# A change to a kernel

A Trainium2 kernel in Tile for eight cores. Each change is traced through the code before it is run; then its result is given, and at the end why.

## The inputs

From the reference program:

~~~python
kernel_name = 'mk_cond_seq_d2_seqx_r2_1871d7'
~~~

The reference program's inputs, by name, type and shape, before any split over the cores:

~~~text
x: bfloat16 [8, 512, 576]
cond_1152: bfloat16 [8, 576]
L0_cond_W_qkv: bfloat16 [576, 1728]
L0_cond_b_qkv: bfloat16 [1728]
L0_cond_W_proj: bfloat16 [576, 576]
L0_cond_b_proj: bfloat16 [576]
L0_cond_W_fc1: bfloat16 [576, 2304]
L0_cond_b_fc1: bfloat16 [2304]
L0_cond_W_fc2: bfloat16 [2304, 576]
L0_cond_b_fc2: bfloat16 [576]
L0_cond_W_ada: bfloat16 [576, 3456]
L0_cond_b_ada: bfloat16 [3456]
L1_cond_P: bfloat16 [576, 64]
L1_cond_W: bfloat16 [2016, 576]
L1_cond_b: bfloat16 [2016]
~~~

## The kernel

This version passes the check below.

~~~python
import numpy as np
import concourse.bass as bass
from concourse import mybir
from concourse.libnrt import (
    PhysicalAddress,
    get_dma_mask_from_physical,
    logical_to_physical_core_id,
)
BF = mybir.dt.bfloat16
F32 = mybir.dt.float32
U32 = mybir.dt.uint32
ALU = mybir.AluOpType
ACT = mybir.ActivationFunctionType
L, C, H, D, FF, R = 512, 576, 16, 36, 2304, 64
NV = 2016
EPS = 1e-6
def input_shard_spec():
    return {
        "x": (("core_a", "core_b", "hbm"), None, None),
        "L1_cond_W": (("core_a", "core_b", "hbm"), None),
        "L1_cond_b": (("core_a", "core_b", "hbm"),),
    }
def _kw(j):
    return 128 if j < 4 else 64
def _kb(j):
    return 128 if j < 4 else 65
def kernel(tc, ins, outs):
    nc = tc.nc
    V, S, G, T = nc.vector, nc.scalar, nc.gpsimd, nc.tensor
    x, c = ins["x"], ins["cond_1152"]
    out = outs[0]
    eye = np.eye(128, dtype=np.float32)
    iu = np.triu(np.ones((64, 64), np.float32), 1)
    consts = np.zeros((128, 256), np.float32)
    consts[:, :128] = eye
    consts[:64, 128:192] = iu
    consts[:64, 192:256] = iu + 0.5 * np.eye(64)
    consts_d = nc.inline_tensor(consts.astype(mybir.dt.np(BF)), "consts_f")
    offs = np.array([[64 + b * NV + i * 63 - i * (i - 1) // 2 - i - 1 for b in range(8)] for i in range(64)], np.uint32)
    offs_d = nc.inline_tensor(offs, "offs_c")
    TAGS = {"hT": "a", "x3T": "a", "Wqkv": "h", "W2": "h", "W1": "i", "gath2": "i", "qkd": "j", "gath0": "j",
            "WadaA": "k", "gath1": "k", "xh": "l", "xh2": "l", "WLT": "lt", "mrow": "lt", "x3": "b", "oT": "b", "ob": "o2", "va": "o2"}
    ET = mybir.EngineType
    with (
        tc.sbuf_pool(name="w", bufs=1) as wp,
        tc.sbuf_pool(name="s2", bufs=2) as s2,
        tc.sbuf_pool(name="qr", bufs=2) as qp,
        tc.psum_pool(name="pa", bufs=2) as pa,
        tc.psum_pool(name="pb", bufs=1) as pb,
        tc.psum_pool(name="pm", bufs=3) as pmm,
        tc.tile_pool(name="dr", bufs=1, space=bass.MemoryType.DRAM) as dp,
    ):
        def wt(shape, dt, name):
            return wp.tile(shape, dt, name=name, tag=TAGS.get(name, name))
        def halves(ap):
            return ap.rearrange("p (n c) -> p n c", n=2)
        region = tc.manual_schedule(engines={ET.PE, ET.Activation, ET.DVE, ET.Pool})
        region.__enter__()
        region_sp = tc.manual_schedule(engines={ET.SP})
        region_sp.__enter__()
        xt = wt([128, 4, C], BF, "xt")
        call = wt([8, C], BF, "call")
        conb = wt([128, 256], BF, "conb")
        con = wt([128, 256], F32, "con")
        off_a = wt([64, 8], U32, "off_a")
        off_s = wt([64, 1], U32, "off_s")
        WadaA = wt([128, 5, 2 * C], BF, "WadaA")
        WadaS = wt([128, 5, 288], BF, "WadaS")
        Wqkv = wt([128, 5, 3 * C], BF, "Wqkv")
        Wpr = wt([128, 5, C], BF, "Wpr")
        b2b = wt([128, C], BF, "b2b")
        P = wt([128, 5, R], BF, "P")
        WL = wt([126, 2, C], BF, "WL")
        WLT = wt([128, 5, 252], BF, "WLT")
        def load_w(t, w, b, c0, c1, o, eng):
            n = c1 - c0
            eng.dma_start(out=t[:, 0:4, o:o + n], in_=w[0:512, c0:c1].rearrange("(k p) c -> p k c", p=128))
            eng.dma_start(out=t[0:64, 4, o:o + n], in_=w[512:576, c0:c1])
            eng.dma_start(out=t[64:65, 4, o:o + n], in_=b[c0:c1].rearrange("(o c) -> o c", o=1))
        wada, bada = ins["L0_cond_W_ada"], ins["L0_cond_b_ada"]
        wqkv, bqkv = ins["L0_cond_W_qkv"], ins["L0_cond_b_qkv"]
        Pd = ins["L1_cond_P"]
        nc.scalar.dma_start(out=call[:], in_=c[:, :])
        nc.scalar.dma_start(out=conb[:], in_=consts_d[:, :])
        nc.scalar.dma_start(out=P[:, 0:4, :], in_=Pd[0:512, :].rearrange("(k p) c -> p k c", p=128))
        nc.scalar.dma_start(out=P[0:64, 4, :], in_=Pd[512:576, :])
        pid = nc.scalar.partition_id()
        for t0, t1 in ((0, 1), (1, 2), (2, 4)):
            nc.sync.dma_start(out=xt[:, t0:t1, :], in_=x[0, 128 * t0:128 * t1, :].rearrange("(t p) c -> p t c", p=128))
        for k in range(0, 4, 2):
            nc.sync.dma_start(out=WadaA[:, k:k + 2, :], in_=wada[k * 128:(k + 2) * 128, 0:2 * C].rearrange("(k p) c -> p k c", p=128))
        nc.sync.dma_start(out=WadaA[0:64, 4, :], in_=wada[512:576, 0:2 * C])
        nc.sync.dma_start(out=WadaA[64:65, 4, :], in_=bada[0:2 * C].rearrange("(o c) -> o c", o=1))
        load_w(Wqkv, wqkv, bqkv, 0, C, 0, nc.sync)
        load_w(Wqkv, wqkv, bqkv, C, 2 * C, C, nc.sync)
        pid_sp = nc.sync.partition_id()
        cs_ = bass.ds(pid_sp * 288 + 2 * C, 288)
        nc.sync.dma_start(out=WadaS[:, 0:4, :], in_=wada[0:512, cs_].rearrange("(k p) c -> p k c", p=128))
        nc.sync.dma_start(out=WadaS[0:64, 4, :], in_=wada[512:576, cs_])
        nc.sync.dma_start(out=WadaS[64:65, 4, :], in_=bada.rearrange("(o c) -> o c", o=1)[:, cs_])
        nc.sync.dma_start(out=WL[:], in_=ins["L1_cond_W"].rearrange("(t p) c -> p t c", p=126))
        nc.sync.dma_start(out=WLT[64:65, 4, :], in_=ins["L1_cond_b"].rearrange("(o c) -> o c", o=1))
        load_w(Wqkv, wqkv, bqkv, 2 * C, 3 * C, 2 * C, nc.sync)
        nc.sync.dma_start(out=off_a[:], in_=offs_d[:, :])
        ones_b = wt([128, 128], BF, "ones_b")
        G.memset(ones_b[:], 1.0)
        mhalf = wt([128, 4], F32, "mhalf")
        G.memset(mhalf[:], -0.5)
        warm = wt([128, 1], F32, "warm")
        S.activation(warm[:], mhalf[:, 0:1], ACT.Exp)
        pads = {}
        def pad(name, n=1, bufs=2, dt=F32):
            if name not in pads:
                pads[name] = [0, []]
                for b in range(bufs):
                    t = wp.tile([128, n, 128], dt, name="%s_%d" % (name, b))
                    G.memset(t[:], 0.0)
                    pads[name][1].append(t)
            e = pads[name]
            e[0] += 1
            return e[1][e[0] % len(e[1])]
        for nm, n, bufs, dt in (("Gram", 1, 1, F32), ("Gramh", 1, 1, BF), ("Wh", 2, 2, BF), ("t1h", 1, 1, BF), ("cth", 1, 1, BF)):
            pad(nm, n, bufs, dt)
        PT = wt([128, 640], F32, "PT")
        V.memset(PT[:], 0.0)
        zb = wt([128, 10], BF, "zb")
        V.memset(zb[:], 0.0)
        hT = wt([128, 5, L], BF, "hT")
        V.memset(hT[64:65, 4, :], 1.0)
        pcol = pb.tile([128, 5, 8], F32, name="pcol", tag="qr")
        V.memset(pcol[:, 4, :], 0.0)
        def dummy(n):
            for _ in range(n):
                wrm = pa.tile([128, 512], F32, name="wrm", tag="ss")
                T.matmul(wrm[:, 0:256], lhsT=ones_b[:], rhs=ones_b[:, None, :].broadcast_to([128, 2, 128]), start=True, stop=True)
        CP = 640
        st = wt([128, 8, 2, 6], F32, "st")
        mv = wt([128, 8, 2], F32, "mv")
        rs = wt([128, 8], F32, "rs")
        def ln_stats(src, t0, nt, sl):
            for t in range(t0, t0 + nt):
                for g in range(2):
                    V.bn_stats(st[:, sl + t, g, :], src[:, t, g * 288:(g + 1) * 288])
                V.bn_aggr(mv[:, sl + t, :], st[:, sl + t, :, :])
            a, b = sl + t0, sl + t0 + nt
            V.tensor_scalar(rs[:, a:b], mv[:, a:b, 1], EPS, None, ALU.add)
            G.tensor_tensor(rs[:, a:b], rs[:, a:b], mhalf[:, 0:nt], ALU.pow)
        def ln_norm(dst, src, t0, nt, sl):
            for t in range(t0, t0 + nt):
                V.tensor_scalar(dst[:, t, :], src[:, t, :], mv[:, sl + t, 0:1], rs[:, sl + t:sl + t + 1], ALU.subtract, ALU.mult)
        ada = wt([128, 6, 5], F32, "ada")
        def mod_T(dst, src, t0, nt, s_sc, s_sh, j):
            w = _kw(j)
            pt = pmm.tile([128, L], BF, name="ptr", tag="mm")
            for t in range(nt):
                T.transpose(pt[0:w, t * 128:(t + 1) * 128], src[:, t0 + t, j * 128:j * 128 + w], idb)
            d_ = dst[0:w, j, t0 * 128:(t0 + nt) * 128]
            def evac(on_act):
                if on_act:
                    S.activation(d_, pt[0:w, 0:nt * 128], ACT.Identity, scale=ada[0:w, s_sc, j:j + 1], bias=ada[0:w, s_sh, j:j + 1])
                else:
                    V.tensor_scalar(d_, pt[0:w, 0:nt * 128], ada[0:w, s_sc, j:j + 1], ada[0:w, s_sh, j:j + 1], ALU.mult, ALU.add)
            return evac
        idb = conb[:, 0:128]
        idf = con[:, 0:128]
        id64 = con[0:64, 0:64]
        mSU = con[0:64, 128:192]
        mN = con[0:64, 192:256]
        xh = wt([128, 4, C], BF, "xh")
        def q(t, i=0):
            return t[0:64, i, 0:64]
        def mmq(out, lt, li, rt, ri):
            T.matmul(out, lhsT=lt[:, li, :], rhs=rt[:, ri, 0:64], start=True, stop=True)
        def psq(name, n=1):
            return pb.tile([128, n, 64], F32, name=name, tag="qr")
        U = wt([128, 5, 128], BF, "U")
        UT = wt([64, C], BF, "UT")
        UTs = wt([128, C], BF, "UTs")
        Gf = wt([128, C], BF, "Gf")
        Ar = wt([64, 64], F32, "Ar")
        jk = wt([64, 64], F32, "jk")
        def qr_steps():
            pG = psq("pG")
            for j in range(5):
                T.matmul(pG[0:64, 0], lhsT=P[0:_kw(j), j, :], rhs=P[0:_kw(j), j, :], start=(j == 0), stop=(j == 4))
            Gm = pad("Gram")
            V.tensor_copy(q(Gm), pG[0:64, 0])
            Gh = pad("Gramh")
            V.tensor_copy(q(Gh), q(Gm))
            dg = wt([64, 1], F32, "dg")
            V.tensor_tensor_reduce(out=jk[:], in0=q(Gm), in1=id64, scale=1.0, scalar=0.0, op0=ALU.mult, op1=ALU.add, accum_out=dg[:])
            G.tensor_tensor(dg[:], dg[:], mhalf[0:64, 0:1], ALU.pow)
            yield
            pt = pb.tile([64, 640], BF, name="ppt", tag="qr")
            for j in range(5):
                w = _kw(j)
                T.transpose(pt[:, j * 128:j * 128 + w], P[0:w, j, :], idb[0:w, 0:w])
            S.activation(PT[0:64, 0:C], pt[:, 0:C], ACT.Copy)
            Wb = pad("Wh")
            V.tensor_scalar(q(Wb, 0), id64, dg[:], None, ALU.mult)
            V.tensor_scalar(q(Wb, 1), id64, dg[:], None, ALU.mult)
            yield
            NH, NF = 3, 3
            for it in range(NH + NF):
                h = "h" if it < NH else ""
                p1 = psq("p1")
                mmq(p1[:, 0], Gh if h else Gm, 0, Wb, 1)
                t1 = pad("t1" + h)
                V.tensor_copy(q(t1), p1[0:64, 0])
                yield
                p2 = psq("p2")
                mmq(p2[:, 0], Wb, 1, t1, 0)
                ct = pad("ct" + h)
                V.tensor_tensor(q(ct), p2[0:64, 0], mN, ALU.mult)
                yield
                pw = psq("pw", 2)
                mmq(pw[:, 0], ct, 0, Wb, 0)
                mmq(pw[:, 1], Wb, 0, ct, 0)
                Wn = pad("Wh" if it < NH - 1 else "Wb")
                V.scalar_tensor_tensor(Wn[0:64, :, 0:64], Wb[0:64, :, 0:64], 1.5, pw[0:64], ALU.mult, ALU.subtract)
                Wb = Wn
                yield
            Q1 = wt([64, 2, 64], F32, "Q1")
            pu = psq("pu", 6)
            T.matmul(pu[:, 5], lhsT=Wb[:, 1, :], rhs=PT[:, 0:64], start=True, stop=True)
            for j in range(5):
                T.matmul(pu[:, j], lhsT=PT[:, j * 128:(j + 1) * 128], rhs=Wb[:, 1, 0:64], start=True, stop=True)
            V.tensor_copy(Q1[:], pu[0:64, 0:6:5, :])
            V.tensor_copy(U[:, :, 0:64], pu[:, 0:5, :])
            yield
            put = pb.tile([128, 640], BF, name="put", tag="qr")
            for j in range(5):
                T.transpose(put[:, j * 128:(j + 1) * 128], U[:, j, :], idb)
            V.tensor_copy(UT[:], put[0:64, 0:C])
            VV = Q1
            NSW = 12
            d0 = wt([64, 1], F32, "d0")
            V.tensor_tensor_reduce(out=jk[:], in0=Q1[:, 0, :], in1=id64, scale=1.0, scalar=0.0, op0=ALU.mult, op1=ALU.add, accum_out=d0[:])
            d = d0
            for it in range(NSW + 1):
                sg = qp.tile([64, 1], F32, name="sg")
                V.tensor_scalar(sg[:], d[:], 0.0, 2.0, ALU.is_ge, ALU.mult)
                if it == NSW:
                    V.tensor_scalar(sg[:], sg[:], -1.0, None, ALU.add)
                    break
                u = qp.tile([64, 1], F32, name="u")
                V.scalar_tensor_tensor(u[:], sg[:], -1.0, d[:], ALU.add, ALU.add)
                Us, LT = pad("Us"), pad("LT")
                V.reciprocal(u[:], u[:])
                V.scalar_tensor_tensor(q(Us), VV[:, 0, :], u[:], mSU, ALU.mult, ALU.mult)
                G.tensor_tensor(q(LT), VV[:, 1, :], mSU, ALU.mult)
                yield 1.9
                pv2 = psq("pv2", 2)
                mmq(pv2[:, 0], LT, 0, Us, 0)
                mmq(pv2[:, 1], Us, 0, LT, 0)
                d = qp.tile([64, 1], F32, name="d")
                V.tensor_tensor_reduce(out=jk[:], in0=pv2[0:64, 0], in1=id64, scale=-1.0, scalar=d0[:], op0=ALU.mult, op1=ALU.add, accum_out=d[:])
                VV = qp.tile([64, 2, 64], F32, name="VV")
                V.tensor_tensor(VV[:], Q1[:], pv2[0:64], ALU.subtract)
            V.tensor_scalar(UTs[0:64, :], UT[:], sg[:], None, ALU.mult)
            Au = pad("Au", 1, 1)
            B, N, Zs = pad("B", 1, 1), pad("N", 1, 1), pad("Zs", 1, 1)
            EF = pad("EF", 2)
            N2 = pad("N2", 1, 1)
            SC = 2.0 ** -6
            V.scalar_tensor_tensor(q(Au), Ar[:], SC, mSU, ALU.mult, ALU.mult)
            yield 1.3
            pAT = pb.tile([128, 128], F32, name="pAT", tag="qr")
            T.transpose(pAT[:], Au[:, 0, :], idf)
            V.tensor_tensor(q(B), q(Au), pAT[0:64, 0:64], ALU.subtract)
            yield 1.3
            pN = psq("pN")
            mmq(pN[:, 0], B, 0, B, 0)
            V.tensor_copy(q(N), pN[0:64, 0])
            yield 1.3
            pN2 = psq("pN2")
            mmq(pN2[:, 0], N, 0, N, 0)
            V.tensor_copy(q(N2), pN2[0:64, 0])
            yield 1.3
            pN3 = psq("pN3")
            mmq(pN3[:, 0], N, 0, N2, 0)
            N3 = wt([64, 64], F32, "N3")
            V.tensor_copy(N3[:], pN3[0:64, 0])
            ev = wt([64, 64], F32, "ev")
            V.tensor_scalar(ev[:], N3[:], -1.0 / 720, None, ALU.mult)
            V.scalar_tensor_tensor(ev[:], q(N2), 1.0 / 24, ev[:], ALU.mult, ALU.add)
            V.scalar_tensor_tensor(ev[:], q(N), -0.5, ev[:], ALU.mult, ALU.add)
            V.scalar_tensor_tensor(q(Zs), N3[:], -1.0 / 5040, id64, ALU.mult, ALU.add)
            V.scalar_tensor_tensor(q(Zs), q(N2), 1.0 / 120, q(Zs), ALU.mult, ALU.add)
            V.scalar_tensor_tensor(q(Zs), q(N), -1.0 / 6, q(Zs), ALU.mult, ALU.add)
            yield 1.3
            pod = psq("pod")
            mmq(pod[:, 0], B, 0, Zs, 0)
            V.tensor_tensor(q(EF, 0), ev[:], pod[0:64, 0], ALU.subtract)
            V.tensor_tensor(q(EF, 1), ev[:], pod[0:64, 0], ALU.add)
            yield 1.3
            for it in range(6):
                pe = psq("pe", 2)
                mmq(pe[:, 0], EF, 1, EF, 0)
                mmq(pe[:, 1], EF, 0, EF, 1)
                E2 = pad("EF")
                V.scalar_tensor_tensor(E2[0:64, :, 0:64], EF[0:64, :, 0:64], 2.0, pe[0:64], ALU.mult, ALU.add)
                EF = E2
                yield 1.3
            Fs = pad("Fs", 1, 1, BF)
            V.tensor_copy(q(Fs), q(EF, 1))
            for n in range(2):
                cs = slice(n * 288, (n + 1) * 288)
                pg = pb.tile([128, 512], F32, name="pg", tag="qr")
                T.matmul(pg[:, 0:288], lhsT=Fs[:, 0, :], rhs=UTs[:, cs], start=True, stop=True)
                V.tensor_scalar(Gf[0:64, cs], pg[0:64, 0:288], sg[:], None, ALU.mult)
                yield 1.3
        qr_it = qr_steps()
        due = [0.0, 1.0]
        def qr(n=1):
            for _ in range(n):
                due[:] = [0.0, next(qr_it, None) or 1.0]
        def tick(us):
            due[0] += us
            if due[0] >= due[1]:
                qr()
        dummy(9)
        ln_stats(xt, 0, 1, 0)
        scT = wt([128, 5], BF, "scT")
        V.memset(scT[:], 1.0)
        scF = wt([128, 5, 8], F32, "scF")
        sce = wt([128, 5, 8], F32, "sce")
        scP = wt([128, 5, 2, 8], BF, "scP")
        for j in range(5):
            T.matmul(pcol[0:_kw(j), j, :], lhsT=call[:, j * 128:j * 128 + _kw(j)], rhs=idb[0:8, 0:8], start=True, stop=True)
        S.activation(sce[:], pcol[:], ACT.Exp, scale=-1.0)
        V.tensor_scalar(sce[:], sce[:], 1.0, None, ALU.add)
        V.reciprocal(sce[:], sce[:])
        V.tensor_tensor(scF[:], pcol[:], sce[:], ALU.mult)
        S.activation(scT[:, 0:4], scF[:, 0:4, bass.ds(pid, 1)].rearrange("p k o -> p (k o)"), ACT.Copy)
        S.activation(scT[0:64, 4:5], scF[0:64, 4, bass.ds(pid, 1)], ACT.Copy)
        V.tensor_copy(con[:], conb[:])
        qr()
        dummy(2)
        ln_stats(xt, 1, 1, 0)
        qr()
        dummy(2)
        G.tensor_copy(scP[:, :, 0, :], scF[:])
        G.tensor_tensor(scP[:, :, 1, :], scF[:], scP[:, :, 0, :], ALU.subtract)
        G.memset(scP[64:65, 4, 0, :], 1.0)
        G.memset(scP[64:65, 4, 1, :], 0.0)
        ln_stats(xt, 2, 2, 0)
        qr()
        dummy(2)
        qr()
        ln_norm(xh, xt, 0, 4, 0)
        pda = pmm.tile([128, 2, 5], F32, name="pada", tag="mm")
        T.matmul(pda[:].rearrange("p s j -> p (s j)"), lhsT=ones_b[:], rhs=zb[:], start=True, stop=False)
        for k in range(5):
            for s_ in range(2):
                for j in range(5):
                    w = _kw(j)
                    T.matmul(pda[0:w, s_, j:j + 1], lhsT=WadaA[0:_kb(k), k, s_ * C + j * 128:s_ * C + j * 128 + w],
                             rhs=scT[0:_kb(k), k:k + 1], start=False, stop=False)
            if k == 1:
                dummy(1)
                qr()
                mods = [mod_T(hT, xh, 0, 4, 1, 0, j) for j in range(1)]
            if k == 3:
                mods.append(mod_T(hT, xh, 0, 4, 1, 0, 1))
        T.matmul(pda[:].rearrange("p s j -> p (s j)"), lhsT=ones_b[:], rhs=zb[:], start=False, stop=True)
        V.tensor_copy(ada[:, 0, 0:4], pda[:, 0, 0:4])
        V.tensor_scalar(ada[:, 1, 0:4], pda[:, 1, 0:4], 1.0, None, ALU.add)
        V.tensor_copy(ada[0:64, 0, 4:5], pda[0:64, 0, 4:5])
        V.tensor_scalar(ada[0:64, 1, 4:5], pda[0:64, 1, 4:5], 1.0, None, ALU.add)
        for j in range(2):
            mods[j](j % 2 == 1)
        for nm, n, bufs in (("Wb", 2, 2), ("t1", 1, 1), ("ct", 1, 1)):
            pad(nm, n, bufs)
        for j in range(2, 5):
            mod_T(hT, xh, 0, 4, 1, 0, j)(j % 2 == 1)
        qkd = wt([128, 9, L], BF, "qkd")
        qkp = [wt([128, 8, L], BF, "qp"), wt([128, 8, L], BF, "kp")]
        nd = 0
        def qk_chunk(m, on_act):
            pq = pmm.tile([128, L], F32, name="pq", tag="mm")
            for k in range(5):
                T.matmul(pq[:], lhsT=Wqkv[0:_kb(k), k, m * 128:(m + 1) * 128], rhs=hT[0:_kb(k), k, :], start=(k == 0), stop=(k == 4))
                tick(0.3)
            if on_act:
                S.activation(qkd[:, m, :], pq[:], ACT.Copy)
            else:
                V.tensor_copy(qkd[:, m, :], pq[:])
            for sec in range(2):
                for h in range(H):
                    r0 = sec * C + 36 * h
                    a, b = max(r0, m * 128), min(r0 + 36, (m + 1) * 128)
                    if a < b:
                        p = 64 * (h % 2) + a - r0
                        eng = nc.sync if nonlocal_nd[0] % 3 else nc.gpsimd
                        nonlocal_nd[0] += 1
                        eng.dma_start(out=qkp[sec][p:p + b - a, h // 2, :], in_=qkd[a - m * 128:b - m * 128, m, :])
        nonlocal_nd = [0]
        va = wt([128, 4, H, 37], BF, "va")
        o = wt([128, 4, CP], BF, "o")
        def v_tile(t, n):
            pv = pmm.tile([128, 512], F32, name="pv", tag="mm")
            for k in range(5):
                T.matmul(pv[:, 0:288], lhsT=hT[0:_kb(k), k, t * 128:(t + 1) * 128],
                         rhs=Wqkv[0:_kb(k), k, 2 * C + n * 288:2 * C + (n + 1) * 288], start=(k == 0), stop=(k == 4))
            tick(0.7)
            V.tensor_copy(va[:, t, 8 * n:8 * n + 8, 0:36], pv[:, 0:288].rearrange("p (h d) -> p h d", d=36))
        qT, kT = qkp
        HQ = 256
        pTs = {}
        def scores(u):
            hf, hp = divmod(u, 8)
            q0 = hf * HQ
            pT = s2.tile([128, 2, 2, 2, HQ], BF, name="pT", bufs=5)
            pTs[u] = pT
            for kk in range(2):
                ps = pa.tile([128, 2, 2, HQ], F32, name="ps", tag="ss")
                for i in range(2):
                    kt = 2 * kk + i
                    for e in range(2):
                        T.matmul(ps[:, e, i, :], lhsT=kT[64 * e:64 * e + 36, hp, kt * 128:(kt + 1) * 128],
                                 rhs=qT[64 * e:64 * e + 36, hp, q0:q0 + HQ], start=True, stop=True)
                S.activation(pT[:, kk], ps[:], ACT.Exp, scale=1.0 / 6.0)
            tick(0.6)
        def values(u):
            hf, hp = divmod(u, 8)
            pT = pTs.pop(u)
            po = pmm.tile([128, 2, 2, 37], F32, name="po", tag="mm")
            for qt in range(2):
                for e in range(2):
                    for kt in range(4):
                        T.matmul(po[:, qt, e, :], lhsT=pT[:, kt // 2, e, kt % 2, qt * 128:(qt + 1) * 128],
                                 rhs=va[:, kt, 2 * hp + e, :], start=(kt == 0), stop=(kt == 3))
            tick(0.4)
            rc = s2.tile([128, 2, 2, 1], F32, name="rc")
            V.reciprocal(rc[:], po[:, :, :, 36:37])
            V.tensor_tensor(o[:, 2 * hf:2 * hf + 2, hp * 72:(hp + 1) * 72].rearrange("p t (e d) -> p t e d", e=2),
                            po[:, :, :, 0:36], rc[:].broadcast_to([128, 2, 2, 36]), ALU.mult)
        vmy = wt([8, 252], F32, "vmy")
        amy = wt([8, 288], BF, "amy")
        vd = dp.tile([64 + 8 * NV + 64, 1], F32, name="vd")
        ad = dp.tile([8, 8, 288], BF, name="ad")
        vbody = vd[64:64 + 8 * NV, :].rearrange("(b r f) o -> b r (f o)", b=8, r=8)
        zz = wt([1, 64], F32, "zz")
        ga = wt([128, C], BF, "ga")
        gm = wt([128, C], BF, "gm")
        mrow_ = []
        def slice_w():
            for j0, j1 in ((0, 3), (3, 5)):
                pwl = pmm.tile([128, 3, 252], BF, name="pwl", tag="mm")
                for j in range(j0, j1):
                    for t in range(2):
                        T.transpose(pwl[0:_kw(j), j - j0, t * 126:(t + 1) * 126], WL[:, t, j * 128:j * 128 + _kw(j)], idb[0:126, 0:126])
                if j0 == 0:
                    V.tensor_copy(WLT[:, 0:3, :], pwl[:])
                else:
                    V.tensor_copy(WLT[:, 3, :], pwl[:, 0, :])
                    V.tensor_copy(WLT[0:64, 4, :], pwl[0:64, 1, :])
        def slice_a():
            pas = pmm.tile([8, 288], F32, name="pas", tag="mm")
            for k in range(5):
                T.matmul(pas[:], lhsT=scP[0:_kb(k), k, 0, :], rhs=WadaS[0:_kb(k), k, :], start=(k == 0), stop=(k == 4))
            V.tensor_copy(amy[:], pas[:])
        def slice_v():
            pvl = pmm.tile([128, 2, 16], F32, name="pvl", tag="mm")
            for t in range(2):
                for k in range(5):
                    T.matmul(pvl[0:126, t, :], lhsT=WLT[0:_kb(k), k, t * 126:(t + 1) * 126], rhs=scP[0:_kb(k), k, :, :], start=(k == 0), stop=(k == 4))
            vlo = wt([126, 2, 8], F32, "vlo")
            V.tensor_copy(vlo[:], pvl[0:126, :, 8:16])
            vsum = wt([126, 2, 8], F32, "vsum")
            V.tensor_tensor(vsum[:], pvl[0:126, :, 0:8], vlo[:], ALU.add)
            pvt = pmm.tile([8, 256], F32, name="pvt", tag="mm")
            for t in range(2):
                T.transpose(pvt[:, t * 128:t * 128 + 126], vsum[:, t, :], idf[0:126, 0:126])
            V.tensor_copy(vmy[:].rearrange("p (t f) -> p t f", t=2), pvt[:].rearrange("p (t f) -> p t f", t=2)[:, :, 0:126])
            G.memset(zz[:], 0.0)
            nc.sync.dma_start(out=vd[0:64, :].rearrange("n o -> o n"), in_=zz[:])
            nc.sync.dma_start(out=vd[64 + 8 * NV:, :].rearrange("n o -> o n"), in_=zz[:])
            S.activation(off_s[:], off_a[:, bass.ds(pid, 1)], ACT.Copy)
            cvc = tc.collective(replica_groups=[list(range(8))], shared_outs=[vbody, ad[:]], sems=2)
            cv = cvc.__enter__()
            na = cv.remote_dma_broadcast_einops(ad[:], amy[:], remote_sem=cv.sems[1], repeat="R p f -> S p R f")
            nv = cv.remote_dma_broadcast_einops(vbody, vmy[:], remote_sem=cv.sems[0], repeat="R p f -> S p R f")
            def done():
                cv.wait_inc(cv.sems[1], na, acquire=[ad[:]])
                cv.wait_inc(cv.sems[0], nv, acquire=[vbody])
                cvc.__exit__(None, None, None)
            cv_done.append(done)
        cv_done = []
        def rows_in():
            cv_done[0]()
            mrow = wt([1, 2 * C], BF, "mrow")
            mrow_.append(mrow)
            adr = ad[bass.ds(pid_sp, 1), :, :].rearrange("b r f -> b (r f)")
            nc.sync.dma_start(out=mrow[:], in_=adr[:, C:3 * C])
            nc.sync.dma_start(out=ga[:], in_=adr[:, 0:C].broadcast_to([128, C]))
            nc.sync.dma_start(out=gm[:], in_=adr[:, 3 * C:4 * C].broadcast_to([128, C]))
            nc.sync.dma_start(out=b2b[:], in_=ins["L0_cond_b_fc2"].rearrange("(o c) -> o c", o=1).broadcast_to([128, C]))
            G.indirect_dma_start(out=Ar[:], out_offset=None, in_=vd[:, :],
                                 in_offset=bass.IndirectOffsetOnAxis(ap=off_s[:, 0:1], axis=0))
        def mlp_cols():
            mrow = mrow_[0]
            pmc = pmm.tile([128, 2, 5], F32, name="pmc", tag="mm")
            V.memset(pmc[64:128, :, 4:5], 0.0)
            for s_ in range(2):
                for j in range(5):
                    T.matmul(pmc[0:_kw(j), s_, j:j + 1], lhsT=mrow[0:1, s_ * C + j * 128:s_ * C + j * 128 + _kw(j)], rhs=ones_b[0:1, 0:1],
                             start=True, stop=True)
            V.tensor_copy(ada[:, 3, :], pmc[:, 0, :])
            V.tensor_scalar(ada[:, 4, :], pmc[:, 1, :], 1.0, None, ALU.add)
        W2 = None
        qk_chunk(0, True)
        G.memset(U[:], 0.0)
        for nm in ("Us", "LT"):
            pad(nm)
        qk_chunk(4, False)
        qk_chunk(5, True)
        slice_a()
        qk_chunk(1, False)
        slice_w()
        qk_chunk(6, True)
        scores(0)
        slice_v()
        qk_chunk(2, False)
        scores(1)
        G.memset(va[:, :, :, 36:37], 1.0)
        G.memset(UTs[64:128, :], 0.0)
        G.memset(Gf[64:128, :], 0.0)
        qk_chunk(7, False)
        scores(2)
        qk_chunk(3, False)
        scores(3)
        qk_chunk(8, False)
        load_w(Wpr, ins["L0_cond_W_proj"], ins["L0_cond_b_proj"], 0, C, 0, nc.sync)
        rows_in()
        W1 = wt([128, 5, FF], BF, "W1")
        load_w(W1, ins["L0_cond_W_fc1"], ins["L0_cond_b_fc1"], 0, FF, 0, nc.sync)
        v_tile(0, 0)
        v_tile(1, 0)
        scores(4)
        v_tile(2, 0)
        v_tile(3, 0)
        values(0)
        scores(5)
        values(1)
        v_tile(0, 1)
        scores(6)
        values(2)
        v_tile(1, 1)
        scores(7)
        values(3)
        v_tile(2, 1)
        v_tile(3, 1)
        W2 = wt([128, 18, C], BF, "W2")
        nc.sync.dma_start(out=W2[:], in_=ins["L0_cond_W_fc2"].rearrange("(k p) c -> p k c", p=128))
        G.memset(o[:, :, C:CP], 1.0)
        for nm, n, bufs, dt in (("Au", 1, 1, F32), ("B", 1, 1, F32), ("N", 1, 1, F32), ("Zs", 1, 1, F32), ("EF", 2, 2, F32), ("N2", 1, 1, F32), ("Fs", 1, 1, BF)):
            pad(nm, n, bufs, dt)
        scores(8)
        h2T = wt([128, 5, L], BF, "h2T")
        G.memset(h2T[64:65, 4, :], 1.0)
        values(4)
        values(5)
        scores(9)
        G.tensor_tensor(b2b[:], b2b[:], gm[:], ALU.mult)
        values(6)
        values(7)
        oT = wt([128, 4, 5, 128], BF, "oT")
        x2 = wt([128, 4, C], BF, "x2")
        x2p = wt([128, 4, C], BF, "x2p")
        xh2 = wt([128, 4, C], BF, "xh2")
        def o_tr(t, on_act):
            pt = pmm.tile([128, 5, 128], BF, name="pot", tag="mm")
            for j in range(5):
                T.transpose(pt[:, j, :], o[:, t, j * 128:(j + 1) * 128], idb)
            if on_act:
                S.activation(oT[:, t], pt[:], ACT.Copy)
            else:
                V.tensor_copy(oT[:, t], pt[:])
        def proj(t):
            for n in range(2):
                cs = slice(n * 288, (n + 1) * 288)
                pp = pmm.tile([128, 512], F32, name="pp", tag="mm")
                for k in range(5):
                    T.matmul(pp[:, 0:288], lhsT=oT[0:_kb(k), t, k, :], rhs=Wpr[0:_kb(k), k, cs],
                             start=(k == 0), stop=(k == 4))
                tick(0.7)
                V.tensor_tensor(x2[:, t, cs], pp[:, 0:288], ga[:, cs], ALU.mult)
            V.tensor_tensor(x2[:, t, :], x2[:, t, :], xt[:, t, :], ALU.add)
            G.tensor_tensor(x2p[:, t, :], x2[:, t, :], b2b[:], ALU.add)
        scores(10)
        o_tr(0, False)
        values(8)
        scores(11)
        o_tr(1, False)
        proj(0)
        values(9)
        scores(12)
        proj(1)
        mlp_cols()
        values(10)
        scores(13)
        ln_stats(x2, 0, 2, 4)
        values(11)
        scores(14)
        ln_norm(xh2, x2, 0, 2, 4)
        values(12)
        scores(15)
        for j in range(5):
            mod_T(h2T, xh2, 0, 2, 4, 3, j)(False)
        values(13)
        values(14)
        values(15)
        o_tr(2, True)
        o_tr(3, True)
        gT = wt([128, 18, L], BF, "gT")
        def fc1(hf, m):
            a, b = hf * HQ, (hf + 1) * HQ
            p1 = pmm.tile([128, 2, HQ], F32, name="pf1", tag="mm")
            for i in range(2):
                for k in range(5):
                    T.matmul(p1[:, i, :], lhsT=W1[0:_kb(k), k, (m + i) * 128:(m + i + 1) * 128], rhs=h2T[0:_kb(k), k, a:b],
                             start=(k == 0), stop=(k == 4))
            tick(1.0)
            S.activation(gT[:, m:m + 2, a:b], p1[:], ACT.Gelu_apprx_tanh)
        proj(2)
        proj(3)
        ln_stats(x2, 2, 2, 4)
        for m in range(0, 18, 2):
            fc1(0, m)
            if m == 2:
                ln_norm(xh2, x2, 2, 2, 4)
            if m == 8:
                for j in range(5):
                    mod_T(h2T, xh2, 2, 2, 4, 3, j)(False)
        for m in range(0, 18, 2):
            fc1(1, m)
        qr(100)
        x3 = wt([128, 4, CP], BF, "x3")
        G.memset(x3[:, :, C:CP], 0.0)
        ob = wt([128, 4, C], BF, "ob")
        x3T = wt([128, 4, 5, 128], BF, "x3T")
        zT = wt([128, 4, 128], BF, "zT")
        pfs = {}
        def fc2(t, n, mid=None):
            if n == 0:
                pfs[t] = pa.tile([128, 2, 512], F32, name="pf2", tag="ss")
            pf = pfs[t]
            for k in range(18):
                T.matmul(pf[:, n, 0:288], lhsT=gT[:, k, t * 128:(t + 1) * 128], rhs=W2[:, k, n * 288:(n + 1) * 288], start=(k == 0), stop=(k == 17))
                if mid and k in mid:
                    mid[k]()
            cs = slice(n * 288, (n + 1) * 288)
            V.tensor_tensor(x3[:, t, cs], pf[:, n, 0:288], gm[:, cs], ALU.mult)
            V.tensor_tensor(x3[:, t, cs], x3[:, t, cs], x2p[:, t, cs], ALU.add)
        def rot_a1(t):
            pt = pmm.tile([128, 2, 128], BF, name="px", tag="mm")
            for j in range(2):
                T.transpose(pt[:, j, :], x3[:, t, j * 128:(j + 1) * 128], idb)
            S.activation(x3T[:, t, 0:2], pt[:], ACT.Copy)
        def rot_a2(t):
            pt = pmm.tile([128, 3, 128], BF, name="px", tag="mm")
            for j in range(2, 5):
                T.transpose(pt[:, j - 2, :], x3[:, t, j * 128:(j + 1) * 128], idb)
            S.activation(x3T[:, t, 2:5], pt[:], ACT.Copy)
        def rot_a(t):
            pt = pmm.tile([128, 5, 128], BF, name="px", tag="mm")
            for j in range(5):
                T.transpose(pt[:, j, :], x3[:, t, j * 128:(j + 1) * 128], idb)
            S.activation(x3T[:, t], pt[:], ACT.Copy)
        def rot_b(t):
            pz = pmm.tile([128, 128], F32, name="pz", tag="mm")
            for j in range(5):
                T.matmul(pz[:], lhsT=U[:, j, :], rhs=x3T[:, t, j, :], start=(j == 0), stop=(j == 4))
            V.tensor_copy(zT[:, t, :], pz[:])
        def rot_c(t):
            for n in range(2):
                cs = slice(n * 288, (n + 1) * 288)
                pr = pmm.tile([128, 512], F32, name="pr", tag="mm")
                T.matmul(pr[:, 0:288], lhsT=zT[:, t, :], rhs=Gf[:, cs], start=True, stop=True)
                V.tensor_tensor(ob[:, t, cs], pr[:, 0:288], x3[:, t, cs], ALU.add)
        gath0 = wt([128, 7, C], BF, "gath0")
        gath1 = wt([128, 7, C], BF, "gath1")
        gath2 = wt([128, 2, 7, C], BF, "gath2")
        gath = [gath0[:], gath1[:], gath2[:, 0], gath2[:, 1]]
        region_sp.__exit__(None, None, None)
        def send(cc, t):
            for arm in tc.SwitchCoreId([ET.Pool, ET.SP]):
                rank = arm.logical % 8
                root = logical_to_physical_core_id(arm.logical - rank, arm.node_id_4, trn_type="TRN2")
                if rank == 0:
                    if t == 0:
                        cc.wait_entry_barrier(synchronizes=[gath0[:], gath1[:], gath2[:]])
                    total = 0
                    for r in range(1, 8):
                        src = logical_to_physical_core_id(arm.logical + r, arm.node_id_4, trn_type="TRN2")
                        total += bin(get_dma_mask_from_physical(src, root)).count("1")
                    nc.sync.dma_start(out=out[0, t * 128:(t + 1) * 128, :], in_=ob[:, t, :])
                    cc.wait_inc(cc.sems[t], total, acquire=[gath[t]])
                    nc.sync.dma_start(out=out[1:8, t * 128:(t + 1) * 128, :].rearrange("b p c -> p b c"), in_=gath[t])
                else:
                    pa_ = PhysicalAddress.from_phys(root, node_id=arm.node_id_4)
                    cc.remote_dma(gath[t][:, rank - 1, :], ob[:, t, :], remote_sem=cc.sems[t],
                                  pid=pa_.pnc, routing_id=pa_.rid, dma_engine_mask=get_dma_mask_from_physical(arm.pa.phys, root))
        with tc.collective(replica_groups=[list(range(8))], shared_outs=[gath0[:], gath1[:], gath2[:]], sems=4) as cc:
            for t in range(4):
                mid0 = {8: lambda: rot_a(t - 1), 14: lambda: rot_b(t - 1)} if t else None
                fc2(t, 0, mid0)
                if t:
                    mid1 = {2: lambda: rot_c(t - 1)}
                    if t == 3:
                        mid1[10] = lambda: rot_a1(3)
                    fc2(t, 1, mid1)
                    send(cc, t - 1)
                else:
                    fc2(t, 1)
            rot_a2(3)
            rot_b(3)
            rot_c(3)
            send(cc, 3)
        region.__exit__(None, None, None)
~~~

## The check

Each version is built for the chip and then run in the instruction-level simulator with its race detector on. The run must end, and the outputs must be finite and agree with the reference within bounds. A version can fail by a data race, a semaphore race, a deadlock, NaN or inf, wrong values, a read of memory that it has not written, or a refusal by the build. The simulator fills memory that was never written with NaN and refuses most reads of bytes that still belong to an earlier tile. Tile gives a tile its slot at its first write; tiles of one tag take their slots in the order in which the code first writes them, while other ready work may be reordered; a deadlock over slots is found when the kernel is built.

## Change 1, to the kernel above

~~~diff
--- before.py
+++ after.py
@@ -80,13 +80,11 @@
         wada, bada = ins["L0_cond_W_ada"], ins["L0_cond_b_ada"]
         wqkv, bqkv = ins["L0_cond_W_qkv"], ins["L0_cond_b_qkv"]
         Pd = ins["L1_cond_P"]
-        nc.scalar.dma_start(out=call[:], in_=c[:, :])
-        nc.scalar.dma_start(out=conb[:], in_=consts_d[:, :])
-        nc.scalar.dma_start(out=P[:, 0:4, :], in_=Pd[0:512, :].rearrange("(k p) c -> p k c", p=128))
-        nc.scalar.dma_start(out=P[0:64, 4, :], in_=Pd[512:576, :])
-        pid = nc.scalar.partition_id()
+        nc.sync.dma_start(out=conb[:], in_=consts_d[:, :])
         for t0, t1 in ((0, 1), (1, 2), (2, 4)):
             nc.sync.dma_start(out=xt[:, t0:t1, :], in_=x[0, 128 * t0:128 * t1, :].rearrange("(t p) c -> p t c", p=128))
+            if t0 == 0:
+                nc.sync.dma_start(out=call[:], in_=c[:, :])
         for k in range(0, 4, 2):
             nc.sync.dma_start(out=WadaA[:, k:k + 2, :], in_=wada[k * 128:(k + 2) * 128, 0:2 * C].rearrange("(k p) c -> p k c", p=128))
         nc.sync.dma_start(out=WadaA[0:64, 4, :], in_=wada[512:576, 0:2 * C])
@@ -108,6 +106,9 @@
         G.memset(mhalf[:], -0.5)
         warm = wt([128, 1], F32, "warm")
         S.activation(warm[:], mhalf[:, 0:1], ACT.Exp)
+        pid = nc.scalar.partition_id()
+        nc.gpsimd.dma_start(out=P[:, 0:4, :], in_=Pd[0:512, :].rearrange("(k p) c -> p k c", p=128))
+        nc.gpsimd.dma_start(out=P[0:64, 4, :], in_=Pd[512:576, :])
         pads = {}
         def pad(name, n=1, bufs=2, dt=F32):
             if name not in pads:
@@ -143,8 +144,17 @@
                     V.bn_stats(st[:, sl + t, g, :], src[:, t, g * 288:(g + 1) * 288])
                 V.bn_aggr(mv[:, sl + t, :], st[:, sl + t, :, :])
             a, b = sl + t0, sl + t0 + nt
-            V.tensor_scalar(rs[:, a:b], mv[:, a:b, 1], EPS, None, ALU.add)
-            G.tensor_tensor(rs[:, a:b], rs[:, a:b], mhalf[:, 0:nt], ALU.pow)
+            G.tensor_scalar(rs[:, a:b], mv[:, a:b, 1], EPS, -0.5, ALU.add, ALU.pow)
+        def ln_stats_act(src, t0, nt):
+            jka = s2.tile([128, C], BF, name="jka", bufs=1)
+            sm = wt([128, 4, 3], F32, "sm")
+            for t in range(t0, t0 + nt):
+                S.activation(jka[:], src[:, t, :], ACT.Copy, accum_out=sm[:, t, 0:1])
+                S.activation(sm[:, t, 1:2], sm[:, t, 0:1], ACT.Copy, scale=-1.0 / C)
+                S.activation(jka[:], src[:, t, :], ACT.Square, bias=sm[:, t, 1:2], accum_out=sm[:, t, 2:3])
+                S.activation(mv[:, t, 1:2], sm[:, t, 2:3], ACT.Copy, scale=1.0 / C)
+                S.activation(mv[:, t, 0:1], sm[:, t, 0:1], ACT.Copy, scale=1.0 / C)
+            G.tensor_scalar(rs[:, t0:t0 + nt], mv[:, t0:t0 + nt, 1], EPS, -0.5, ALU.add, ALU.pow)
         def ln_norm(dst, src, t0, nt, sl):
             for t in range(t0, t0 + nt):
                 V.tensor_scalar(dst[:, t, :], src[:, t, :], mv[:, sl + t, 0:1], rs[:, sl + t:sl + t + 1], ALU.subtract, ALU.mult)
@@ -249,7 +259,7 @@
                 V.reciprocal(u[:], u[:])
                 V.scalar_tensor_tensor(q(Us), VV[:, 0, :], u[:], mSU, ALU.mult, ALU.mult)
                 G.tensor_tensor(q(LT), VV[:, 1, :], mSU, ALU.mult)
-                yield 1.9
+                yield 1.5
                 pv2 = psq("pv2", 2)
                 mmq(pv2[:, 0], LT, 0, Us, 0)
                 mmq(pv2[:, 1], Us, 0, LT, 0)
@@ -264,19 +274,19 @@
             N2 = pad("N2", 1, 1)
             SC = 2.0 ** -6
             V.scalar_tensor_tensor(q(Au), Ar[:], SC, mSU, ALU.mult, ALU.mult)
-            yield 1.3
+            yield 1.0
             pAT = pb.tile([128, 128], F32, name="pAT", tag="qr")
             T.transpose(pAT[:], Au[:, 0, :], idf)
             V.tensor_tensor(q(B), q(Au), pAT[0:64, 0:64], ALU.subtract)
-            yield 1.3
+            yield 1.0
             pN = psq("pN")
             mmq(pN[:, 0], B, 0, B, 0)
             V.tensor_copy(q(N), pN[0:64, 0])
-            yield 1.3
+            yield 1.0
             pN2 = psq("pN2")
             mmq(pN2[:, 0], N, 0, N, 0)
             V.tensor_copy(q(N2), pN2[0:64, 0])
-            yield 1.3
+            yield 1.0
             pN3 = psq("pN3")
             mmq(pN3[:, 0], N, 0, N2, 0)
             N3 = wt([64, 64], F32, "N3")
@@ -288,12 +298,12 @@
             V.scalar_tensor_tensor(q(Zs), N3[:], -1.0 / 5040, id64, ALU.mult, ALU.add)
             V.scalar_tensor_tensor(q(Zs), q(N2), 1.0 / 120, q(Zs), ALU.mult, ALU.add)
             V.scalar_tensor_tensor(q(Zs), q(N), -1.0 / 6, q(Zs), ALU.mult, ALU.add)
-            yield 1.3
+            yield 1.0
             pod = psq("pod")
             mmq(pod[:, 0], B, 0, Zs, 0)
             V.tensor_tensor(q(EF, 0), ev[:], pod[0:64, 0], ALU.subtract)
             V.tensor_tensor(q(EF, 1), ev[:], pod[0:64, 0], ALU.add)
-            yield 1.3
+            yield 1.0
             for it in range(6):
                 pe = psq("pe", 2)
                 mmq(pe[:, 0], EF, 1, EF, 0)
@@ -301,7 +311,7 @@
                 E2 = pad("EF")
                 V.scalar_tensor_tensor(E2[0:64, :, 0:64], EF[0:64, :, 0:64], 2.0, pe[0:64], ALU.mult, ALU.add)
                 EF = E2
-                yield 1.3
+                yield 1.0
             Fs = pad("Fs", 1, 1, BF)
             V.tensor_copy(q(Fs), q(EF, 1))
             for n in range(2):
@@ -309,7 +319,7 @@
                 pg = pb.tile([128, 512], F32, name="pg", tag="qr")
                 T.matmul(pg[:, 0:288], lhsT=Fs[:, 0, :], rhs=UTs[:, cs], start=True, stop=True)
                 V.tensor_scalar(Gf[0:64, cs], pg[0:64, 0:288], sg[:], None, ALU.mult)
-                yield 1.3
+                yield 1.0
         qr_it = qr_steps()
         due = [0.0, 1.0]
         def qr(n=1):
@@ -319,8 +329,7 @@
             due[0] += us
             if due[0] >= due[1]:
                 qr()
-        dummy(9)
-        ln_stats(xt, 0, 1, 0)
+        dummy(7)
         scT = wt([128, 5], BF, "scT")
         V.memset(scT[:], 1.0)
         scF = wt([128, 5, 8], F32, "scF")
@@ -329,51 +338,66 @@
         for j in range(5):
             T.matmul(pcol[0:_kw(j), j, :], lhsT=call[:, j * 128:j * 128 + _kw(j)], rhs=idb[0:8, 0:8], start=True, stop=True)
         S.activation(sce[:], pcol[:], ACT.Exp, scale=-1.0)
+        ln_stats(xt, 0, 1, 0)
+        V.tensor_copy(con[:], conb[:])
         V.tensor_scalar(sce[:], sce[:], 1.0, None, ALU.add)
         V.reciprocal(sce[:], sce[:])
         V.tensor_tensor(scF[:], pcol[:], sce[:], ALU.mult)
         S.activation(scT[:, 0:4], scF[:, 0:4, bass.ds(pid, 1)].rearrange("p k o -> p (k o)"), ACT.Copy)
         S.activation(scT[0:64, 4:5], scF[0:64, 4, bass.ds(pid, 1)], ACT.Copy)
-        V.tensor_copy(con[:], conb[:])
-        qr()
-        dummy(2)
+        ln_stats_act(xt, 2, 2)
+        qr()
+        dummy(3)
         ln_stats(xt, 1, 1, 0)
         qr()
+        ln_norm(xh, xt, 0, 2, 0)
         dummy(2)
         G.tensor_copy(scP[:, :, 0, :], scF[:])
         G.tensor_tensor(scP[:, :, 1, :], scF[:], scP[:, :, 0, :], ALU.subtract)
         G.memset(scP[64:65, 4, 0, :], 1.0)
         G.memset(scP[64:65, 4, 1, :], 0.0)
-        ln_stats(xt, 2, 2, 0)
         qr()
         dummy(2)
         qr()
-        ln_norm(xh, xt, 0, 4, 0)
+        ptrs = [pa.tile([128, 4, 512], BF, name="ptr4", tag="ss"), pa.tile([128, 4, 512], BF, name="ptr4", tag="ss")]
+        def x_tr(t):
+            for j in range(5):
+                w = _kw(j)
+                T.transpose(ptrs[j // 4][0:w, j % 4, t * 128:(t + 1) * 128], xh[:, t, j * 128:j * 128 + w], idb)
         pda = pmm.tile([128, 2, 5], F32, name="pada", tag="mm")
-        T.matmul(pda[:].rearrange("p s j -> p (s j)"), lhsT=ones_b[:], rhs=zb[:], start=True, stop=False)
-        for k in range(5):
+        def pada(k):
             for s_ in range(2):
                 for j in range(5):
                     w = _kw(j)
                     T.matmul(pda[0:w, s_, j:j + 1], lhsT=WadaA[0:_kb(k), k, s_ * C + j * 128:s_ * C + j * 128 + w],
                              rhs=scT[0:_kb(k), k:k + 1], start=False, stop=False)
-            if k == 1:
-                dummy(1)
-                qr()
-                mods = [mod_T(hT, xh, 0, 4, 1, 0, j) for j in range(1)]
-            if k == 3:
-                mods.append(mod_T(hT, xh, 0, 4, 1, 0, 1))
+        T.matmul(pda[:].rearrange("p s j -> p (s j)"), lhsT=ones_b[:], rhs=zb[:], start=True, stop=False)
+        x_tr(0)
+        qr()
+        x_tr(1)
+        ln_norm(xh, xt, 2, 2, 0)
+        pada(0)
+        pada(1)
+        qr()
+        x_tr(2)
+        qr()
+        x_tr(3)
+        qr()
+        pada(2)
+        pada(3)
+        qr()
+        pada(4)
         T.matmul(pda[:].rearrange("p s j -> p (s j)"), lhsT=ones_b[:], rhs=zb[:], start=False, stop=True)
-        V.tensor_copy(ada[:, 0, 0:4], pda[:, 0, 0:4])
-        V.tensor_scalar(ada[:, 1, 0:4], pda[:, 1, 0:4], 1.0, None, ALU.add)
-        V.tensor_copy(ada[0:64, 0, 4:5], pda[0:64, 0, 4:5])
-        V.tensor_scalar(ada[0:64, 1, 4:5], pda[0:64, 1, 4:5], 1.0, None, ALU.add)
-        for j in range(2):
-            mods[j](j % 2 == 1)
+        V.tensor_copy(ada[:, 0, :], pda[:, 0, :])
+        V.tensor_scalar(ada[:, 1, :], pda[:, 1, :], 1.0, None, ALU.add)
+        for j in range(5):
+            w = _kw(j)
+            if j % 2:
+                S.activation(hT[0:w, j, :], ptrs[j // 4][0:w, j % 4, :], ACT.Identity, scale=ada[0:w, 1, j:j + 1], bias=ada[0:w, 0, j:j + 1])
+            else:
+                V.tensor_scalar(hT[0:w, j, :], ptrs[j // 4][0:w, j % 4, :], ada[0:w, 1, j:j + 1], ada[0:w, 0, j:j + 1], ALU.mult, ALU.add)
         for nm, n, bufs in (("Wb", 2, 2), ("t1", 1, 1), ("ct", 1, 1)):
             pad(nm, n, bufs)
-        for j in range(2, 5):
-            mod_T(hT, xh, 0, 4, 1, 0, j)(j % 2 == 1)
         qkd = wt([128, 9, L], BF, "qkd")
         qkp = [wt([128, 8, L], BF, "qp"), wt([128, 8, L], BF, "kp")]
         nd = 0
~~~

### Trace

1. Hunks in order.
 - Loads: `call` and `conb` move to `nc.sync`; `P` moves to `nc.gpsimd`; `pid` is read after `warm`.
 - `ln_stats`: one Pool `tensor_scalar` with add and pow. New `ln_stats_act` with tiles `jka` (pool `s2`) and `sm`.
 - `qr_steps`: yields of 1.9 and 1.3 become 1.5 and 1.0.
 - Opening: `dummy(7)`; statistics reordered; `con` copied earlier.
 - First layer norm: two `ptr4` PSUM tiles (tag "ss"), `x_tr`, `pada`, nine `qr()` calls, evacuation straight into `hT`.

2. Loads. `conb` is now first on the SP queue and `call` follows `xt[:, 0:1]`. Their readers (`pcol` matmuls, `con` copy) come later in the code, and Tile derives the waits. `P[:, 0:4, :]` and `P[0:64, 4, :]` are traced before the first `qr()`, whose reads use `P[0:_kw(j), j, :]`, so rows 64 to 127 of block 4 stay unread. A plain copy from GpSimd is legal. `pid` is first used in the `scT` copies, after its new position. Closed.

3. Statistics on Pool. `G.tensor_scalar(rs[:, a:b], mv[:, a:b, 1], EPS, -0.5, ALU.add, ALU.pow)` gives (var+EPS)^-0.5, the same quantity as before. Both operands are in SBUF, which GpSimd may access. The old code already ran `ALU.pow` on this engine in tensor_tensor form; the Trainium skill does not say whether the tensor_scalar form differs, and nothing in the printed lines forbids it.

4. Statistics on ScalarE, t = 2 then 3. The first activation sums x into `sm[:, t, 0:1]`; the second makes -mean in `sm[:, t, 1:2]`; `ACT.Square` with that bias sums (x-mean)^2 into `sm[:, t, 2:3]`; two copies write variance to `mv[:, t, 1:2]` and mean to `mv[:, t, 0:1]`. This matches the [mean, var] order that `ln_norm` reads. The sums are fp32; only the discarded `jka` is bf16. All of `sm` that is read was written just before.
 Can a read of `sm` be stale on one engine? These are visible accesses to tiles, so Tile tracks them and places the waits. `rs[:, 2:4]` then comes from `mv[:, 2:4, 1]`, before `ln_norm(xh, xt, 2, 2, 0)`.

5. SBUF space, since the kernel is nearly full. Bytes per partition, padded to 32:
 - `xt`, `call`, `conb`, `con`, offsets: 7360. Tag k 11520, `WadaS` 2880, tag h 20736, `Wpr` 5760, `b2b` 1152, `P` 640, `WL` 2304, lt 2528: running 54880.
 - ones/mhalf/warm 320, pads 12288, `PT` and `zb` 2592, tag a 5120, st/mv/rs/ada 608, `xh` 4608: 80416.
 - `U`, `UT`, `UTs`, `Gf` 4736; `Ar`, `jk`, `dg`, `Q1`, `d0`, `N3`, `ev` 1600; sc tiles 512; tag j 9216; `qp` and `kp` 16384; o2 4736; `o` 5120: 122720.
 - vmy, amy, zz, ga, gm, vlo, vsum 4288; tag i 23040; `h2T` 5120; tag b 5120; `x2` and `x2p` 9216; `gT` 18432; `zT` 1024: 188960.
 - `s2`: 20480 for `pT` and 64 for `rc`; `qr` pool 1216: 210720.
 New: `jka` 1152 and `sm` 64, giving 211936. The Trainium skill's SBUF page puts the usable size at about 208 KiB, 212992 bytes. About 1056 bytes remain: tight, but it fits.

6. PSUM space. `ptr4` is [128, 4, 512] bf16, 4096 bytes, two banks, the size of `ps`. Pool `pa` stays at four banks, with `pb` one and `pm` three: eight. Slots: the last `dummy(2)` precedes the `ptrs` writes and no `wrm` follows; the next "ss" tile is `ps` in `scores(0)`, after the `hT` evacuations. No slot cycle.

7. `x_tr`. For t = 0, j = 0..3 go to `ptrs[0]` rows 0..3 and j = 4 to `ptrs[1][0:64, 0, 0:128]`. Each output is 128 contiguous bf16 elements on an aligned start inside one bank. `xh[:, 0:2]` is normalised before `x_tr(0)`, `xh[:, 2:4]` before `x_tr(2)`. After t = 3 all 512 columns that are read exist, on partitions 0:w only.

8. `pda`. The zero matmul with start=True covers 128 x 10 columns, then `pada(k)` runs 0..4 with start=False, then the zero matmul with stop=True. Do the interleaved transposes or qr matmuls clear its bits? The zero region is one bank, and these outputs lie in other live tiles' banks, so no. `ada[:, 0, :]` now copies column 4 on all partitions; rows 64:128 of it hold the zeros of the first matmul, so they are written. Closed.

9. Evacuation. V reads `ptrs[0]` row 0 and S reads row 1, both in bank 0. Do two engines collide there? The Trainium skill's PSUM page says such concurrent reads raise an error. Tile's bank tracking serialises two engines on one bank within a tensor, and both are slices of the same tile, so a wait separates them. Same for rows 2 and 3. `hT[64:65, 4, :]` keeps its 1.0, because j = 4 writes rows 0:64.

10. The qr position. Nine calls precede `qk_chunk(0)`, against five before. Step 1 is the Gram, step 2 `PT`, then three per iteration: it = 0 takes 3-5, it = 1 takes 6-8, it = 2 takes 9-11. Is `pad("Wb")` met before its two-plane creation? It is first requested in step 11; the creation with n = 2 follows step 9. Closed.
 `G.memset(U[:], 0.0)` follows `qk_chunk(0)`, whose fourth tick (1.2 against 1.0) runs step 10. `U` is written in step 21, so the memset does not wipe it.
 `con` is copied before the first `qr()`, which reads `id64`. `pcol` shares tag "qr"; its last read, for `scF`, also precedes it.

11. Faster ticks. Is `Ar` read before `rows_in()` traces its gather? Before it come 45 ticks of 0.3 and four of 0.6, 15.9 in all. Each step takes at least 1.0, so at most about 15 steps are added to 9: step 24 at the latest. Sweep yields occupy steps 22 to 33 and `Ar` is read in step 34. It closes. The sweep's `Us` and `LT` pads are created after `qk_chunk(0)`, well before step 22. Later pads inside `qr_steps` carry their own counts, such as `pad("EF", 2)`. `qr(100)` still completes the generator.

12. Cross-engine order. Every new wait points to an instruction earlier in the code: ACT sums need `xt`; Pool's pow needs ACT; V's `ln_norm` needs Pool; PE's transposes need V. Engines kept in code order therefore cannot form a cycle. `scT` is written before the ACT statistics, and `pada(0)` reads it later.

13. Weighing. No access lacks a writer and no slot or bank is short. The riskiest new access is the V and S read of `ptrs[0]` in one bank, closed by both going through the same tile `ptrs[j // 4]`. What remains open is the SBUF margin of about 1,000 bytes and builder acceptance of the Pool pow form. The forecast is that the version passes.

Verdict before the run: it passes the check (chance of passing: 82 in 100).

### Result

The version was refused by the build.

~~~text
AssertionError: tensor_scalar on nc.gpsimd: op0=add and op1=pow must each be one of bypass, add, subtract, mult, max, min, is_equal, is_gt, is_ge, is_le, is_lt, the Pool engine's TENSOR_SCALAR op set (neuron-cc: NCC_IXCG966 "Instruction engine check failed (Pool)"; a bit-vector op pair is a Vector-engine-only form there, NCC_IBIR766). not_equal and the bit-vector ops run on nc.vector.tensor_scalar; divide, pow, mod and abs_max on neither engine's tensor_scalar
~~~

## Trying a fix

The message refuses a Pool `tensor_scalar` with op0=add and op1=pow. The listed op set holds add but not pow, and pow runs on neither engine's `tensor_scalar`. Change 1 fused the epsilon add and the power in `ln_stats`, and wrote the same pair in the new `ln_stats_act`. The message names no call; `ln_stats(xt, 0, 1, 0)` is traced first. Both printed calls carry the slip. Step 3 left the form open instead of checking it. The repair must compute (var+EPS)^-0.5 without pow in that form. `G.tensor_tensor` with `mhalf` and `ALU.pow` was already accepted in the passing kernel. The add stays on `G.tensor_scalar`, so the work stays off Vector as the change intended; moving it to Vector would undo that.

~~~diff
--- before.py
+++ after.py
@@ -145,5 +145,6 @@
                 V.bn_aggr(mv[:, sl + t, :], st[:, sl + t, :, :])
             a, b = sl + t0, sl + t0 + nt
-            G.tensor_scalar(rs[:, a:b], mv[:, a:b, 1], EPS, -0.5, ALU.add, ALU.pow)
+            G.tensor_scalar(rs[:, a:b], mv[:, a:b, 1], EPS, None, ALU.add)
+            G.tensor_tensor(rs[:, a:b], rs[:, a:b], mhalf[:, 0:nt], ALU.pow)
         def ln_stats_act(src, t0, nt):
             jka = s2.tile([128, C], BF, name="jka", bufs=1)
@@ -155,5 +156,6 @@
                 S.activation(mv[:, t, 1:2], sm[:, t, 2:3], ACT.Copy, scale=1.0 / C)
                 S.activation(mv[:, t, 0:1], sm[:, t, 0:1], ACT.Copy, scale=1.0 / C)
-            G.tensor_scalar(rs[:, t0:t0 + nt], mv[:, t0:t0 + nt, 1], EPS, -0.5, ALU.add, ALU.pow)
+            G.tensor_scalar(rs[:, t0:t0 + nt], mv[:, t0:t0 + nt, 1], EPS, None, ALU.add)
+            G.tensor_tensor(rs[:, t0:t0 + nt], rs[:, t0:t0 + nt], mhalf[:, 0:nt], ALU.pow)
         def ln_norm(dst, src, t0, nt, sl):
             for t in range(t0, t0 + nt):
~~~

Add is in the printed Pool set, and the power returns to the form that passed. `nt` is 1 or 2, within the four columns of `mhalf`. No tile is added, so the margin of about 1,000 bytes stays, and each Pool pair works on the same 128 partitions. The open risks are the single-op form on Pool and a second fault behind the refusal, such as the `accum_out` activations or the SBUF margin. Neither looks likely. Chance of passing: 82 in 100.

The patched version passed the check.

The run confirms that Pool takes `tensor_scalar` with `ALU.add` alone; it did not test either hunk alone, and the patched version was not run on a chip. The patch cures the fault for the check and gives up only the fusion: each statistics call has two Pool instructions. The add could also go on `V.tensor_scalar`, as before the change. The text before the patch says that step 3 "left the form open"; step 3 in fact accepted it, and step 13 left it open.

## Why change 1 failed

An op has to be in the set of the instruction form that carries it, on the engine that runs it. Change 1 put `ALU.pow` in `G.tensor_scalar`, and `pow` is in neither engine's `tensor_scalar` set. That rule and the set come from the build's message. Before the change these lines were safe because the epsilon add ran as `V.tensor_scalar` with a single op, and the power ran only as `G.tensor_tensor` with `mhalf` as its exponent.

On a chip. The build refuses this version, so no program exists and nothing reaches a chip.

The trace in hindsight. Step 3 went wrong. It quoted the faulty line, noted that the old code used `ALU.pow` "in tensor_tensor form", and closed with "nothing in the printed lines forbids it". That assumed an op accepted in one instruction is accepted in another, and closed on the absence of a rule. The printed code held a hint: `mhalf`, a tile filled with -0.5, feeds `pow` as a tensor operand for `rs` and for `dg`, where a scalar -0.5 would have been simpler. That suggests the scalar form was unavailable but does not prove it; the op set itself is only in the message.

Step 13 named this acceptance as open, yet ranked the shared bank of `ptrs[0]` as the riskiest access, and its forecast that the version passes was false.

Step 10's counts are right: nine calls stand before `qk_chunk(0)`, against five before the change. The patched version passed with the step 5 buffers unchanged.

To carry over. When a change puts an op into another instruction form or on another engine, as in fusing a Vector add and a Pool power into one Pool `tensor_scalar`, check each op against the op set of that form on that engine; `pow` accepted in `tensor_tensor` says nothing of `tensor_scalar`, and a constant tile that feeds `pow` is a hint that the scalar form may be refused.
